# A change to a kernel

A Trainium2 kernel in raw Bass. Each change is traced through the code before it is run; then its result is given, and at the end why.

## The inputs

From the reference program:

~~~python
kernel_name = 'mk_prb_d2_jaxref_r8_0c3c84'
~~~

The reference program's inputs, by name, type and shape:

~~~text
L0_attn_x: float32 [8, 512, 128]
L0_attn_Q: float32 [64, 128, 16]
L0_attn_K: float32 [64, 128, 16]
L0_attn_V: float32 [64, 128, 16]
L0_attn_W: float32 [128, 64, 16]
L0_ffn_router_weight: float32 [32, 128]
L0_ffn_e_score_bias: float32 [32]
L0_ffn_gate_up_proj: float32 [32, 128, 128]
L0_ffn_down_proj: float32 [32, 128, 64]
L0_ffn_shared_gate_w: float32 [128, 128]
L0_ffn_shared_up_w: float32 [128, 128]
L0_ffn_shared_down_w: float32 [128, 128]
L1_attn_norm_w: float32 [128]
L1_attn_Wq: float32 [128, 128]
L1_attn_Wk: float32 [128, 64]
L1_attn_Wv: float32 [128, 64]
L1_attn_Wo: float32 [128, 128]
L1_attn_gate: float32 []
L1_attn_log_temperature: float32 []
L1_ffn_qweights: int32 [6, 128, 128]
L1_ffn_scales: float32 [6, 128, 8]
L1_ffn_biases: float32 [6, 128]
L1_ffn_lora_a: float32 [6, 32, 128]
L1_ffn_lora_b: float32 [6, 128, 32]
L1_ffn_ln_gamma: float32 [3, 128]
L1_ffn_ln_beta: float32 [3, 128]
~~~

## The kernel

This version passes the check below. Parts that the changes do not touch are left out, as marked.

~~~python
from contextlib import ExitStack
import concourse.bass as bass
from concourse import mybir
F32 = mybir.dt.float32
F32R = mybir.dt.float32r
BF16 = mybir.dt.bfloat16
I32 = mybir.dt.int32
U32 = mybir.dt.uint32
ACT = mybir.ActivationFunctionType
ALU = mybir.AluOpType
AX = mybir.AxisListType.X
P = 128
B, T, D = 8, 512, 128
TILES = T // P
H0, DQ = 16, 64
PAIRS = H0 // 2
E, I, TOPK = 32, 64, 6
UNITS = 1 + E // 2
H1, KV1, HD1 = 4, 2, 32
# ... lines 20 to 29 left out
SCALE0 = (DQ / D) / DQ
OUT0 = 1.0 / H0
G = 4
ROUNDS0 = B * PAIRS
# ... lines 34 to 40 left out
TURNS = 5
VHALVES = H0 * DQ // 512
# ... lines 43 to 48 left out
def split_matmul(nc, out, lhs, rhs, start, stop, **kw):
    (lh, ll), (rh, rl) = lhs, rhs
    nc.tensor.matmul(out, lh, rh, start=start, stop=False, **kw)
    nc.tensor.matmul(out, lh, rl, start=False, stop=False, **kw)
    return nc.tensor.matmul(out, ll, rh, start=False, stop=stop, **kw)
class Chain:
    def __init__(self, eng, sem, base):
        self.eng, self.sem, self.base, self.n = eng, sem, base, 0
    def step(self, ins):
        ins.then_inc(self.sem, 1)
        self.n += 1
        self.eng.wait_ge(self.sem, self.base + self.n)
        return self
def build(nc, a, out_dram):
    with ExitStack() as ctx:
        def sb(name, shape, dt=F32):
            return ctx.enter_context(nc.sbuf_tensor(name, shape, dt))
        def sem(name):
            return ctx.enter_context(nc.semaphore(name))
        x_all = sb("x_all", [P, B, TILES, D])
        v_all = sb("v_all", [P, TILES, H0 * DQ])
        with ExitStack() as first:
            wqkv_hi = first.enter_context(nc.sbuf_tensor("wqkv_hi", [P, 3, PAIRS, P], F32R))
            with ExitStack() as raw:
                wqkv_raw = raw.enter_context(nc.sbuf_tensor("wqkv_raw", [P, 3, PAIRS, P], F32))
            wqkv_lo = first.enter_context(nc.sbuf_tensor("wqkv_lo", [P, 3, PAIRS, P], F32R))
        pt1 = sb("pt1", [P, 2, TILES, TILES, P])
        wqkv_rest = sb("wqkv_rest", [P, 2 * 3 * PAIRS * P - 2 * TILES * TILES * P])
        with ExitStack() as raw:
            down_raw = raw.enter_context(nc.sbuf_tensor("down_raw", [P, UNITS, D], F32))
        down_lo = sb("down_lo", [P, UNITS, D], F32R)
        down_hi = sb("down_hi", [P, UNITS, D], F32R)
        with ExitStack() as raw:
# ... lines 82 to 91 stand in the diff
        wo1 = sb("wo1", [P, D])
        gate1 = sb("gate1", [P, 1])
        temp1 = sb("temp1", [P, 2])
# ... lines 95 to 100 left out
        ident = sb("ident", [P, P])
# ... lines 102 to 108 left out
        xt_hi = sb("xt_hi", [P, 2, T], F32R)
        xt_lo = sb("xt_lo", [P, 2, T], F32R)
# ... lines 111 to 121 left out
        rrow = sb("rrow", [P, 2, T])
# ... lines 123 to 125 left out
        pt = sb("pt", [P, 2, TILES, TILES, P])
# ... lines 127 to 129 left out
        rl, rexp, comb = (sb(n, [P, TILES, E]) for n in ("rl", "rexp", "comb"))
# ... lines 131 to 170 left out
        xn1 = [rows(room[g][:, 0:T]) for g in range(G)]
        ht = [room[g][:, T:2 * T] for g in range(G)]
        gt = [room[g][:, 2 * T:3 * T] for g in range(G)]
        zn = [rows(room[g][:, 3 * T:4 * T]) for g in range(G)]
        qkv1 = [rows(room[g][:, 4 * T:6 * T]) for g in range(G)]
        kn1 = [rows(room[g][:, 6 * T:7 * T]) for g in range(G)]
        y1t = [room[g][:, 7 * T:8 * T] for g in range(G)]
# ... lines 178 to 180 left out
        bank = [psum[:, i, :] for i in range(8)]
# ... lines 182 to 189 left out
                return (bank[4], bank[5]) if n % PAIRS == 0 else (bank[6], bank[5])
            return bank[6], bank[7]
        def logits_bank(b):
# ... lines 193 to 198 stand in the diff
        wqkv_loaded = [sem(f"wqkv_loaded{i}") for i in range(3)]
        router_loaded = sem("router_loaded")
        gu_loaded = sem("gu_loaded")
# ... lines 202 to 210 left out
        rw_hi_ready = sem("rw_hi_ready")
        rw_lo_ready = sem("rw_lo_ready")
# ... lines 213 to 227 left out
        rl_ready = sem("rl_ready")
# ... lines 229 to 236 left out
        qk_lo_ready = sem("qk_lo_ready")
# ... lines 238 to 244 left out
        pt_ready = sem("pt_ready")
        pt4_ready = sem("pt4_ready")
        spread_ready = sem("spread_ready")
        sums_turned = sem("sums_turned")
        rrow_ready = sem("rrow_ready")
# ... lines 250 to 253 left out
        y_divided = sem("y_divided")
# ... lines 255 to 259 left out
        y_done = sem("y_done")
        y_ready = sem("y_ready")
# ... lines 262 to 271 left out
        acc_copied = sem("acc_copied")
        acc_turned = sem("acc_turned")
        acc_done = sem("acc_done")
        x1_ready = sem("x1_ready")
        rows_done = sem("rows_done")
        rows_ready = sem("rows_ready")
# ... lines 278 to 291 left out
        f_done = sem("f_done")
        h_ready = sem("h_ready")
        ffn_done = sem("ffn_done")
        ffn_ready = sem("ffn_ready")
        stored = sem("stored")
# ... lines 297 to 311 left out
        out_v = out_dram.rearrange("b (t p) d -> b p t d", p=P)
        GROUPS = B // G
# ... lines 314 to 345 left out
        def _(sp):
            def load_x(b):
                sp.dma_start(x_all[:, b, :, :], x_v[b, :, :, :]).then_inc(x_loaded[b], 16)
            wqkv_v = a["wqkv"].rearrange("p (a b n) -> p a b n", a=3, n=P)
            load_x(0)
# ... lines 351 to 357 stand in the diff
                sp.dma_start(dst, src).then_inc(w_loaded, 16)
            for b in range(1, B):
                load_x(b)
            def store_weights(b):
                sp.wait_ge(combt_ready, b + 1)
                sp.dma_start(weights[b, :, :].rearrange("e (t q) -> (e t) q", q=P), combt).then_inc(combt_stored, 16)
                sp.wait_ge(combt_stored, 16 * (b + 1))
            def spread_weights(b, u):
                m = b * (UNITS - 1) + u - 1
                if m >= CROWS:
                    sp.wait_ge(hm_ready, m - CROWS + 1)
# ... lines 369 to 371 left out
            def store_sums(b):
                sp.wait_ge(rinv0_copied, b + 1)
                sp.dma_start(sums[b, :, :, :].rearrange("p h (t q) -> (p h t) q", q=P), rinv0_rows).then_inc(rinv0_stored, 16)
            def spread_sums0(b, p):
                n = b * PAIRS + p
                if n >= RROWS:
                    sp.wait_ge(y_divided, n - RROWS + 1)
                for h in range(2):
                    sp.dma_start(rrow0[n % RROWS][h * DQ:(h + 1) * DQ, :], sums[b, p, h, :].partition_broadcast(DQ)).then_inc(rrow0_loaded[n % RROWS], 16)
            for b in range(B):
# ... lines 382 to 386 left out
                sp.wait_ge(rinv0_stored, 16 * (b + 1))
                for u in range(2, UNITS):
# ... lines 389 to 392 left out
                    if b == 0:
                        sp.wait_ge(y_done, PAIRS)
                        if u == 2:
                            for dst, src in lora_loads:
                                sp.dma_start(dst, src).then_inc(lora_loaded, 16)
                if b == 0:
                    sp.wait_ge(hm_ready, UNITS - 1)
                    sp.wait_ge(y_divided, PAIRS)
# ... lines 401 to 410 stand in the diff
            pool.memset(mhalf[:, :], -0.5).then_inc(pool_setup, 1)
            setup.n += 1
            setup.step(pool.memset(ident[:, :], 0.0))
            pool.affine_select(out=ident[:, :], in_=ident[:, :], compare_op=ALU.not_equal, fill=1.0, base=0,
                               pattern=[[-1, P]], channel_multiplier=1).then_inc(ident_ready, 1)
            def inv_sqrt0(b):
                s = slice(b * TILES, (b + 1) * TILES)
# ... lines 418 to 428 left out
            for half in range(2):
                s = slice(half * TILES // 2, (half + 1) * TILES // 2)
                pool.wait_ge(var_ready, half + 1)
                pool.tensor_tensor(rstd[:, s], var[:, s], mhalf[:, s], ALU.pow).then_inc(rstd_ready, 1)
            causal_pieces(later0, hide0, DQ)
            pool.memset(corr[:, :, E:E + 2], GONE).then_inc(mask_ready, 1)
            def spread_sums1(n):
# ... lines 436 to 438 left out
                heads = rinv1[:, :].rearrange("p (h t) -> p t h", h=H1)
                pool.tensor_copy(spread[:, :, :].rearrange("p t (h m) -> p t h m", h=H1),
                                 heads.unsqueeze(3).to_broadcast([P, TILES, H1, HD1])).then_inc(spread_ready, 1)
            def divide_pair(b, p):
                n = b * PAIRS + p
                pool.wait_ge(rrow0_loaded[n % RROWS], 32 * (n // RROWS + 1))
                pool.wait_ge(y_ready, n + 1)
                pool.tensor_tensor(yt[:, p, :], yt[:, p, :], rrow0[n % RROWS], ALU.mult).then_inc(y_divided, 1)
            def low_part(b, u):
                pool.wait_ge(hi_ready, b * UNITS + u + 1)
                pool.tensor_tensor(hm_lo[u % 3], sg[u % 3], hm_hi[u % 3].bitcast(F32), ALU.subtract).then_inc(pool_lo_ready, 1)
            def low_values(b, pairs):
                for p in pairs:
                    pool.wait_ge(y_hi_ready, b * PAIRS + p + 1)
                    pool.tensor_tensor(y_lo[:, p, :], yt[:, p, :], y_hi[:, PAIRS - 1 - p, :].bitcast(F32), ALU.subtract).then_inc(pool_y_lo_ready, 1)
# ... lines 454 to 460 left out
            def split_w_out():
                pool.wait_ge(w_out_hi_ready, 1)
                pool.tensor_tensor(w_out_lo[:, :, :], w_out0[:, :, :], w_out_hi[:, :, :].bitcast(F32), ALU.subtract).then_inc(w_out_lo_ready, 1)
            def split_down(k):
                u = DOWN_PIECES[k]
                pool.wait_ge(down_hi_ready, k + 1)
                pool.tensor_tensor(down_lo[:, u, :], down_raw[:, u, :], down_hi[:, u, :].bitcast(F32), ALU.subtract).then_inc(down_lo_ready, 1)
# ... lines 468 to 483 left out
            def second_layer_weights():
# ... lines 485 to 490 left out
                pool.tensor_tensor(lin[:, :, :], lin[:, :, :], wf, ALU.add).then_inc(lin_ready, 1)
# ... lines 492 to 514 left out
            for q in range(GROUPS):
                n0 = q * G
                def inv_sqrt(k, g):
# ... lines 518 to 520 left out
                    pool.tensor_tensor(nmr[:, s], nmean[:, s], rstd[:, s], ALU.mult).then_inc(nmr_ready, 1)
                def add_rows1(g):
                    pool.wait_ge(tr1_done[g], q + 1)
                    pool.tensor_tensor(xn1[g], xn1[g], x_all[:, n0 + g, :, :], ALU.add).then_inc(xr_ready[g], 1)
                def inv_norms(g, half):
                    c = slice(half * TILES // 2 * (H1 + KV1), (half + 1) * TILES // 2 * (H1 + KV1))
                    pool.wait_ge(ss1_ready, n0 + g + 1)
                    pool.tensor_tensor(rn1[:, g, c], ss1[:, g, c], mhalf[:, 0:TILES // 2 * (H1 + KV1)], ALU.pow).then_inc(rn1_ready, 1)
                def norm_qk(g):
                    pool.wait_ge(rn1_ready, 2 * (n0 + g) + 2)
                    rn = rn1[:, g, :].rearrange("p (t h) -> p t h", t=TILES)
                    setup.step(pool.tensor_tensor(rn[:, :, 0:H1], rn[:, :, 0:H1], temp1[:, 1:2].unsqueeze(1).to_broadcast([P, TILES, H1]), ALU.mult))
                    qv = qkv1[g][:, :, 0:H1 * HD1].rearrange("p t (h d) -> p t h d", d=HD1)
                    kv = qkv1[g][:, :, H1 * HD1:QK].rearrange("p t (h d) -> p t h d", d=HD1)
                    pool.tensor_tensor(qv, qv, rn[:, :, 0:H1].unsqueeze(3).to_broadcast([P, TILES, H1, HD1]), ALU.mult)
                    kn_v = kn1[g].rearrange("p t (h r d) -> p t h r d", r=H1 // KV1, d=HD1)
                    for r in range(H1 // KV1):
                        last = pool.tensor_tensor(kn_v[:, :, :, r, :], kv,
                                                  rn[:, :, H1:H1 + KV1].unsqueeze(3).to_broadcast([P, TILES, KV1, HD1]), ALU.mult)
                    last.then_inc(qkn_ready, 1)
# ... lines 541 to 568 stand in the diff
                inv_sqrt(2, 0)
                inv_sqrt(2, 1)
                inv_norms(1, 1)
# ... lines 572 to 578 left out
                for g in range(G):
# ... lines 580 to 582 left out
                    if g < G - 1:
                        pool.wait_ge(rrow_ready, n0 + g + 1)
                        pool.wait_ge(y_ready, copied1(n0 + g + 1))
                        pool.tensor_tensor(y1t[g], y1t[g], rrow[:, 0, :], ALU.mult).then_inc(y_divided, 1)
        @block.scalar
        def _(act):
# ... lines 589 to 592 left out
            def high_wqkv(i):
                ab, pairs = WQKV_PIECES[i]
                act.wait_ge(wqkv_loaded[i], 16)
# ... lines 596 to 602 stand in the diff
                act.activation(xt_hi[:, 0, c], bank[4 + half][:, 0:T // 2], ACT.Copy).then_inc(xt_hi_ready, 1)
            high_wqkv(1)
            def split_gu(k):
                u = GU_PIECES[k]
                act.wait_ge(gu_loaded, 16)
                act.activation(gu_hi[:, u, :], gu_raw[:, u, :], ACT.Copy).then_inc(gu_hi_ready, 1)
            def second_layer_weights():
                act.wait_ge(w_loaded, W_LOADS)
                act.activation(wqkv1[:, :], wqkv1[:, :], ACT.Copy, scale=norm_w[:, 0:1])
                act.activation(wo1[:, :], wo1[:, :], ACT.Copy, scale=gate1[:, 0:1]).then_inc(act_setup, 1)
                act.wait_ge(lora_done, 1)
                act.activation(lora[:, 0:512], bank[4], ACT.Copy).then_inc(lora_taken, 1)
                act.activation(lora[:, 512:NLIN * D], bank[5][:, 0:NLIN * D - 512], ACT.Copy).then_inc(lora_taken, 1)
            def router_exps(b):
                act.wait_ge(rl_ready, b + 1)
                act.activation(rexp[:, :, :], rl[:, :, :], ACT.Exp).then_inc(rexp_done, 1)
            def copy_xt(b):
                act.wait_ge(tr_done, b + 2)
                act.activation(xt_hi[:, b % 2, :], bank[4], ACT.Copy).then_inc(xt_hi_ready, 1)
# ... lines 622 to 629 left out
            def take_values(b, fills):
                for f in fills:
                    t, half = f // VHALVES, f % VHALVES
                    act.wait_ge(v_done, b * FILLS + f + 1)
                    act.activation(v_all[:, t, half * 512:(half + 1) * 512], bank[4 + f % 2], ACT.Copy).then_inc(v_taken, 1)
            def round_q(n, scale):
                act.wait_ge(qk_done, n * 2 + 1)
                act.activation(qk_hi[:, n % 2, 0, :], qk_banks(n)[0], ACT.Copy, scale=scale).then_inc(qk_hi_ready, 1)
            def round_k(n):
                act.wait_ge(qk_done, n * 2 + 2)
                act.activation(qk_hi[:, n % 2, 1, :], qk_banks(n)[1], ACT.Copy).then_inc(qk_hi_ready, 1)
            def take_tile1(rnd):
                act.wait_ge(turned, turn_count(rnd, 4))
                act.activation(turned_rows(rnd)[:, :, 0:2, 1, :], bank[TURN_BANK[4]].rearrange("p (h j q) -> p h j q", h=2, q=P), ACT.Copy).then_inc(pt4_ready, 1)
            def take_sums1(n):
                act.wait_ge(sums_turned, n + 1)
                act.wait_ge(y_divided, ROUNDS0 + n)
                act.activation(rrow[:, 0, :], SUMS, ACT.Copy).then_inc(rrow_ready, 1)
            def take_sums0(b):
                act.wait_ge(rinv0_turned, b + 1)
                act.activation(rinv0_rows, SUMS[0:PAIRS * 2 * TILES, 0:P], ACT.Copy).then_inc(rinv0_copied, 1)
            def copy_y(n):
                act.wait_ge(y_done, n + 1)
                act.activation(yt[:, n % PAIRS, :], bank[6], ACT.Copy).then_inc(y_ready, 1)
            def high_part(n, u):
# ... lines 655 to 660 left out
                act.activation(hm_hi[u % 3], sg[u % 3], ACT.Copy).then_inc(hi_ready, 1)
            def high_values(b, pairs):
                for p in pairs:
                    act.wait_ge(y_divided, b * PAIRS + p + 1)
                    act.activation(y_hi[:, PAIRS - 1 - p, :], yt[:, p, :], ACT.Copy).then_inc(y_hi_ready, 1)
            def copy_acc(b):
                act.wait_ge(acc_done, b + 1)
                act.activation(acc_cols, ACC, ACT.Copy).then_inc(acc_copied, 1)
# ... lines 669 to 673 left out
            def copy_combt(b):
                act.wait_ge(combt_done, b + 1)
                act.activation(combt, bank[7][:, 0:P], ACT.Copy).then_inc(combt_ready, 1)
            def first_layer(b):
                router_exps(b)
                if b == 1:
                    act.activation(temp1[:, 1:2], temp1[:, 0:1], ACT.Exp).then_inc(act_setup, 1)
                    act.wait_ge(lora_taken, 2)
                for p in range(PAIRS):
# ... lines 683 to 692 stand in the diff
                    else:
                        copy_combt(b)
                    if p == 0:
# ... lines 696 to 704 left out
                    if b == 0 and p == len(GU_PIECES):
                        act.wait_ge(w_loaded, W_LOADS)
                        act.activation(w_out0[:, :, :], w_out0[:, :, :], ACT.Copy, scale=OUT0).then_inc(act_setup, 1)
                        act.wait_ge(act_setup, 1)
                        act.activation(w_out_hi[:, :, :], w_out0[:, :, :], ACT.Copy).then_inc(w_out_hi_ready, 1)
                    if b == 0 and p - len(GU_PIECES) - 1 in range(len(DOWN_PIECES)):
                        u = DOWN_PIECES[p - len(GU_PIECES) - 1]
                        act.activation(down_hi[:, u, :], down_raw[:, u, :], ACT.Copy).then_inc(down_hi_ready, 1)
                take_tile1(b * PAIRS + PAIRS - 1)
                for u in range(UNITS):
# ... lines 715 to 717 left out
                    if b == B - 1:
                        if u in ROWS1_AFTER:
                            act.wait_ge(y_done, ROUNDS0)
# ... lines 721 to 741 left out
            def take_ht(q, g, first=0):
                act.wait_ge(tr1_done[g], q + 1)
                act.activation(ht[g], bank[first + g], ACT.Copy).then_inc(ht_ready[g], 1)
# ... lines 745 to 757 left out
            for q in range(GROUPS):
# ... lines 759 to 819 left out
                def copy_y1(g):
                    act.wait_ge(y_done, ROUNDS0 + n0 + g + 1)
                    act.activation(y1t[g], bank[6], ACT.Copy).then_inc(y_ready, 1)
                for r in range(2 * G + 1):
# ... lines 824 to 827 left out
                    if first and g + 1 < G:
                        round_q(ROUNDS0 + n0 + g + 1, 1.0)
                    if r:
                        take_tile1(n - 1)
                    if 0 < r < 2 * G:
                        exps(n, 0)
                    if first and g + 1 < G:
# ... lines 835 to 844 stand in the diff
                            copy_y1(g - 1)
                    if 0 < r < 2 * G:
                        exps(n, 1)
                if q + 1 < GROUPS:
                    take_ht(q + 1, 1)
        @block.vector
        def _(dve):
            chain = Chain(dve, dve_chain, 0)
# ... lines 853 to 857 left out
            def variances0(b):
# ... lines 859 to 862 left out
                dve.tensor_scalar(var[:, s], mv[:, s, 1], EPS, None, ALU.add).then_inc(var_ready, 1)
# ... lines 864 to 874 left out
            def split_xt(b):
                dve.wait_ge(xt_hi_ready, b + 2)
                dve.tensor_tensor(xt_lo[:, b % 2, :], bank[4], xt_hi[:, b % 2, :].bitcast(F32), ALU.subtract).then_inc(xt_lo_ready, 1)
            def split_wqkv(i):
                ab, pairs = WQKV_PIECES[i]
                dve.wait_ge(wqkv_hi_ready, i + 1)
                dve.tensor_tensor(wqkv_lo[:, ab, pairs, :], wqkv_raw[:, ab, pairs, :], wqkv_hi[:, ab, pairs, :].bitcast(F32),
                                  ALU.subtract).then_inc(wqkv_lo_ready, 1)
            def over_experts(v):
                return v.unsqueeze(2).to_broadcast([P, TILES, E])
# ... lines 885 to 896 stand in the diff
                chain.step(dve.reciprocal(ri, sm))
                chain.step(dve.tensor_tensor(rl[:, :, :], rexp[:, :, :], over_experts(ri), ALU.mult))
                chain.step(dve.tensor_tensor(chosen, rl[:, :, :], ebias[:, :].unsqueeze(1).to_broadcast([P, TILES, E]), ALU.add))
            def route_top():
                for t in range(TILES):
                    last = dve.max(top8[:, t, :], corr[:, t, 0:E])
                chain.step(last)
                chain.step(dve.memset(top8[:, :, TOPK:8], GONE))
# ... lines 905 to 916 left out
            def route_divide():
                chain.step(dve.reciprocal(ri, sm))
                dve.tensor_tensor(comb_et, comb[:, :, :], over_experts(ri), ALU.mult).then_inc(comb_ready, 1)
            def route(b, p):
                if p == 1:
                    route_probabilities(b)
                if p == 2:
                    route_top()
                if p == 3:
                    route_mark()
                if p == 4:
                    route_weights(b)
                if p == 5:
                    route_divide()
                if p == 6 and b < B - 1:
                    stats0(b + 1)
                if p == 7 and b < B - 1:
                    variances0(b + 1)
            def rest_q(n, scale):
                dve.wait_ge(qk_hi_ready, n * 2 + 1)
                dve.scalar_tensor_tensor(qk_lo[:, n % 2, 0, :], qk_banks(n)[0], scale, qk_hi[:, n % 2, 0, :].bitcast(F32),
                                         ALU.mult, ALU.subtract).then_inc(qk_lo_ready, 1)
            def rest_k(n):
                dve.wait_ge(qk_hi_ready, n * 2 + 2)
                dve.tensor_tensor(qk_lo[:, n % 2, 1, :], qk_banks(n)[1], qk_hi[:, n % 2, 1, :].bitcast(F32), ALU.subtract).then_inc(qk_lo_ready, 1)
            def take_turned(rnd, steps):
                for s in steps:
                    dve.wait_ge(turned, turn_count(rnd, s))
                    dve.tensor_copy(turned_rows(rnd)[:, s % 2, :, 3 - s // 2, :], bank[TURN_BANK[s]].rearrange("p (j q) -> p j q", q=P)).then_inc(pt_ready, 1)
# ... lines 946 to 961 left out
            def first_variances(half):
# ... lines 963 to 965 left out
                chain.step(last)
                dve.tensor_scalar(var[:, s], mv[:, s, 1], EPS, None, ALU.add).then_inc(var_ready, 1)
            stats0(0)
            for half in range(2):
                first_variances(half)
            split_wqkv(0)
            first_norm_rows()
            for half in range(2):
                c = slice(half * T // 2, (half + 1) * T // 2)
# ... lines 975 to 981 stand in the diff
            take_logits(0)
            split_wqkv(2)
            def gate(n, u):
                dve.wait_ge(silu_done, n + 1)
                dve.tensor_tensor(sg[u % 3], sg[u % 3], UNIT_BANKS[u % 2][1], ALU.mult).then_inc(su_done, 1)
            def low_part(n, u):
                dve.wait_ge(hi_ready, n + 1)
                dve.tensor_tensor(hm_lo[u % 3], sg[u % 3], hm_hi[u % 3].bitcast(F32), ALU.subtract).then_inc(lo_ready, 1)
            def hidden(b, u):
# ... lines 991 to 993 left out
                dve.tensor_tensor(sg[u % 3], sg[u % 3], crow[:, m % CROWS, :], ALU.mult).then_inc(hm_ready, 1)
            def low_values(b, pairs):
                for p in pairs:
                    dve.wait_ge(y_hi_ready, b * PAIRS + p + 1)
                    dve.tensor_tensor(y_lo[:, p, :], yt[:, p, :], y_hi[:, PAIRS - 1 - p, :].bitcast(F32), ALU.subtract).then_inc(y_lo_ready, 1)
            def add_rows(b):
                dve.wait_ge(acc_turned, b + 1)
                x = x_all[:, b, :, :].rearrange("p t d -> p (t d)")
                dve.tensor_tensor(x, x, rows_bank(b), ALU.add).then_inc(x1_ready, 1)
            def first_layer(b):
                for p in range(PAIRS):
                    n = b * PAIRS + p
                    if p == 0:
                        row_maxima(n, 0)
                        row_maxima(n, 1)
                        rest_q(n + 1, SCALE0)
                        rest_k(n + 1)
                        row_maxima(n, 2)
                    else:
# ... lines 1013 to 1015 left out
                        if p < PAIRS - 1:
                            rest_q(n + 1, SCALE0)
# ... lines 1018 to 1028 stand in the diff
                for u in range(UNITS):
                    if u == 0:
                        take_turned(n, [3, 2])
# ... lines 1032 to 1054 left out
            def row_stats(b, src, out_sem):
# ... lines 1056 to 1063 left out
                dve.tensor_scalar(var[:, s], mv[:, s, 1], EPS, None, ALU.add).then_inc(out_sem, 1)
            def norm_rows1(n0, g):
                dve.wait_ge(x1_rstd_ready, n0 + g + 1)
                for t in range(TILES):
                    k = (n0 + g) * TILES + t
                    last = dve.tensor_scalar(xn1[g][:, t, :], x_all[:, n0 + g, t, :], mv[:, k, 0:1], rstd[:, k:k + 1], ALU.subtract, ALU.mult)
# ... lines 1070 to 1073 left out
                dve.wait_ge(lin_done, (q * BLOCKS + k) * G + g + 1)
                row_stats(q * G + g, rows(bank[g]), var1_ready)
            for g in range(G - 1):
                stats1(0, 0, g)
                if g:
                    low_values(B - 1, LAST_VECTOR_Y_LO[g - 1])
            dve.wait_ge(acc_done, B)
            norm_rows1(0, G - 1)
            for q in range(GROUPS):
                n0 = q * G
                def square_qk(g):
                    dve.wait_ge(qkv1_ready, n0 + g + 1)
                    chain.step(dve.tensor_tensor(sq1[g], qkv1[g][:, :, 0:QK], qkv1[g][:, :, 0:QK], ALU.mult))
                    chain.step(dve.tensor_reduce(ss1[:, g, :].rearrange("p (t h) -> p t h", t=TILES), sq1[g].rearrange("p t (h d) -> p t h d", d=HD1), AX, ALU.add))
                    dve.tensor_scalar(ss1[:, g, :], ss1[:, g, :], EPS_L2 * EPS_L2, None, ALU.max).then_inc(ss1_ready, 1)
                def add_hidden(k, g):
                    dve.wait_ge(f_done, (q * (BLOCKS - 1) + k) * G + g + 1)
                    dve.scalar_tensor_tensor(ht[g], bank[g], bias_col[:, 2 * k + 1:2 * k + 2], ht[g], ALU.add, ALU.add).then_inc(h_ready, 1)
                def take_ffn(g):
# ... lines 1093 to 1095 left out
                    dve.tensor_tensor(x, x, bank[g], ALU.add).then_inc(ffn_ready, 1)
# ... lines 1097 to 1129 left out
                def add_attention(g, n0=n0):
                    dve.wait_ge(rows_done, n0 + g + 1)
                    dve.tensor_tensor(x_all[:, n0 + g, :, :].rearrange("p t d -> p (t d)"), rows1_bank(g), xn1[g].rearrange("p t d -> p (t d)"),
                                      ALU.add).then_inc(rows_ready, 1)
                for r in range(2 * G + 1):
# ... lines 1135 to 1147 left out
                    if q + 1 < GROUPS and r == 2 * G:
                        dve.wait_ge(rows_ready, n0 + 2)
# ... lines 1150 to 1152 left out
                    if q == 0 and r in (3, 5):
                        b = B - 2 + r // 4
                        dve.wait_ge(x1_ready, b + 1)
                        row_stats(b, x_all[:, b, :, :], x1_var_ready)
                    if q + 1 < GROUPS and r == 2 * G - 1:
                        dve.wait_ge(rows_ready, n0 + 1)
                        norm_rows1(n0 + G, 0)
                    if 0 < r < 2 * G:
                        row_maxima(n, 2)
                    if r == 1 or first and 0 < g < G - 1:
                        rest_k(ROUNDS0 + n0 + g + 1)
# ... lines 1164 to 1169 stand in the diff
                    stats1(q + 1, 0, 0)
                dve.wait_ge(y_done, ROUNDS0 + n0 + G)
                dve.wait_ge(rrow_ready, n0 + G)
                dve.tensor_tensor(y1t[G - 1], bank[6], rrow[:, 0, :], ALU.mult).then_inc(y_divided, 1)
                if q + 1 < GROUPS:
                    stats1(q + 1, 0, 1)
                add_attention(G - 1)
                if q + 1 < GROUPS:
                    dve.wait_ge(rows_ready, n0 + G)
# ... lines 1179 to 1181 left out
        def _(pe):
            mm = nc.tensor.matmul
            K = dict(skip_group_check=True)
# ... lines 1185 to 1199 left out
            def project_qk(n, which):
                x, p = n // PAIRS % 2, n % PAIRS
                for i in which:
                    rb = qk_banks(n)[i]
                    split_matmul(nc, rb, (wqkv_hi[:, i, p, :], wqkv_lo[:, i, p, :]), (xt_hi[:, x, :], xt_lo[:, x, :]), True, True).then_inc(qk_done, 1)
            def project_values(b, fills):
                for f in fills:
                    t, half = f // VHALVES, f % VHALVES
                    if f >= 2:
                        pe.wait_ge(v_taken, b * FILLS + f - 1)
                    else:
                        pe.wait_ge(qk_lo_ready, b * PAIRS * 2 + f + 1)
# ... lines 1212 to 1215 left out
                    split_matmul(nc, bank[4 + f % 2], (xt_hi[:, b % 2, c], xt_lo[:, b % 2, c]), w, True, True).then_inc(v_done, 1)
            ROWS0 = [slice(0, DQ), slice(DQ, 2 * DQ)]
            def score_products(rnd, c, buf, head_rows):
                hi, lo = qk_hi[:, buf, :, :], qk_lo[:, buf, :, :]
# ... lines 1220 to 1297 left out
            def unit_down(b, u):
# ... lines 1299 to 1305 left out
                split_matmul(nc, ACC, (down_hi[:, u, :], down_lo[:, u, :]), (hm_hi[u % 3], hm_lo[u % 3]), u == 0, False, **K).then_inc(down_done, 1)
# ... lines 1307 to 1325 left out
            def turn_rows(q, g, first=0):
                pe.wait_ge(row1_ready[g], q + 1)
                transpose_rows(bank[first + g], xn1[g]).then_inc(tr1_done[g], 1)
# ... lines 1329 to 1331 left out
            def first_batch_rows():
                for t in range(TILES):
                    pe.wait_ge(row_ready, t + 1)
                    last = nc.tensor.transpose(bank[4 + t // 2][:, t % 2 * P:(t % 2 + 1) * P], xn[:, t, :], ident[:, :])
# ... lines 1336 to 1338 left out
            def router_logits(b):
                pe.wait_ge(xt_lo_ready, b + 2)
                if b:
                    pe.wait_ge(rinv0_copied, b)
                if b == 0:
# ... lines 1344 to 1350 stand in the diff
                nc.tensor.transpose(bank[7][:, 0:P], rexp[:, :, :].rearrange("p t e -> p (t e)"), ident[:, :]).then_inc(combt_done, 1)
            def score0(n, c):
                score_chunk(n, c, n % 2, ROWS0)
            def first_chunks(b):
                n = b * PAIRS
                pe.wait_ge(qk_lo_ready, n * 2 + 2)
                if b:
                    pe.wait_ge(su_done, b * UNITS)
                score0(n, 0)
            def slot(n, head):
# ... lines 1361 to 1363 left out
                    head()
                    return
                if p == 1:
# ... lines 1367 to 1374 stand in the diff
                score0(n, 0)
# ... lines 1376 to 1383 stand in the diff
                    if b:
                        turn_acc(b - 1)
                turn_step(n - 1, 3)
                turn_step(n - 1, 2)
                score_rest(n, n % 2, ROWS0)
                if p < PAIRS - 1:
                    pe.wait_ge(qk_lo_ready, (n + 1) * 2 + 1)
                elif b:
                    pe.wait_ge(x1_ready, b)
                weigh_pair(n - 1)
            def first_head(b):
                if b:
                    project_out(b - 1, 0)
                    unit_down(b - 1, UNITS - 3)
                    project_out(b - 1, 1)
# ... lines 1399 to 1407 stand in the diff
                score0(b * PAIRS, 2)
                if b:
                    project_out(b - 1, 3).then_inc(acc_done, 1)
            def units(b):
# ... lines 1412 to 1421 left out
                pe.wait_ge(y_ready, n)
                weigh_pair(n)
                turn_sums0(b)
                for u in range(2, UNITS):
                    project_unit(b, u)
                    if b < B - 1:
# ... lines 1428 to 1431 left out
                        if u == QK_AFTER:
                            pe.wait_ge(y_ready, n + 1)
                            pe.wait_ge(rl_ready, b + 2)
                            project_qk((b + 1) * PAIRS, range(2))
                        if b == 0 and u == LORA_AFTER:
                            pe.wait_ge(qk_lo_ready, PAIRS * 2 + 2)
# ... lines 1438 to 1440 left out
                    elif u in TURN1_AFTER:
# ... lines 1442 to 1444 left out
                        if g == 2:
                            pe.wait_ge(y_ready, ROUNDS0)
# ... lines 1447 to 1486 left out
            for q in range(GROUPS):
                n0 = q * G
                def turn_q(g):
                    pe.wait_ge(qkn_ready, n0 + g + 1)
                    transpose_rows(bank[6], qkv1[g][:, :, 0:H1 * HD1]).then_inc(qk_done, 1)
                def turn_k(g):
                    transpose_rows(bank[7], kn1[g]).then_inc(qk_done, 1)
                def weigh_batch(g):
# ... lines 1495 to 1500 stand in the diff
                        pe.wait_ge(qkv1_ready, n0 + g)
                    elif q == 0:
                        pe.wait_ge(acc_copied, B)
                    else:
                        pe.wait_ge(y_divided, ROUNDS0 + n0)
                        pe.wait_ge(rows_ready, n0 - 1)
                    o = psum[:, 6:8, :].rearrange("p b n -> p (b n)")
                    for t in range(TILES):
                        last = mm(o[:, t * QKV1:(t + 1) * QKV1], ht[g][:, t * P:(t + 1) * P], wqkv1[:, :], start=True, stop=True)
                    last.then_inc(qkv1_done, 1)
                def turn_norm(k, g):
# ... lines 1512 to 1514 left out
                    elif k:
                        pe.wait_ge(gt_ready, (q * BLOCKS + k - 1) * G + g + 3)
                    elif q and g:
                        pe.wait_ge(rrow_ready, n0)
                    transpose_rows(bank[4 + g % 2], zn[g]).then_inc(znt_done, 1)
                def lin_out(k, g):
                    pe.wait_ge(gt_ready, (q * BLOCKS + k) * G + g + 1)
                    if k < BLOCKS - 1:
                        mm(bank[g], lin[:, 2 * k + 1, :], gt[g], start=True, stop=True).then_inc(f_done, 1)
                        return
# ... lines 1525 to 1531 stand in the diff
                if q == 0:
                    project_out(B - 1, 1)
                    turn_norm(0, 1)
# ... lines 1535 to 1543 stand in the diff
                    lin_out(0, 0)
                    turn_norm(0, 1)
                    turn_rows(q, 3)
# ... lines 1547 to 1550 left out
                lin_out(0, 1)
# ... lines 1552 to 1577 left out
                lin_out(2, 0)
                lin_out(2, 1)
                turn_norm(2, 2)
                turn_norm(2, 3)
                def output_rows(g, n0=n0):
                    pe.wait_ge(rrow_ready, n0 + g + 1)
                    pe.wait_ge(y_divided, ROUNDS0 + n0 + g + 1)
                    for t in range(TILES):
# ... lines 1586 to 1591 stand in the diff
                    score_chunk(ROUNDS0 + n0 * 2 + r, c, (n0 + r // 2) % 2, head_rows1(r))
                pe.wait_ge(qk_lo_ready, (ROUNDS0 + n0) * 2 + 2)
                for g in range(2):
# ... lines 1595 to 1597 left out
                lin_out(2, 2)
                lin_out(2, 3)
                pe.wait_ge(exp_done, exp_count(ROUNDS0 + n0 * 2, 0))
                score1(0, 2)
                for r in range(2 * G + 1):
# ... lines 1603 to 1606 left out
                    if q == 0 and r == 2:
                        pe.wait_ge(qk_lo_ready, (ROUNDS0 + n0 + 1) * 2 + 2)
                        turn_acc(B - 1)
                    if first and 0 < g < G - 1:
                        pe.wait_ge(y_ready, copied1(n0 + g - 1))
                        turn_q(g + 1)
                    if 0 < r < 2 * G:
                        pe.wait_ge(qk_lo_ready, (ROUNDS0 + n0 + g) * 2 + 2)
# ... lines 1615 to 1618 left out
                    if first and 0 < g < G - 1:
                        if g > 1:
                            pe.wait_ge(rows_ready, n0 + g - 1)
# ... lines 1622 to 1637 left out
                    if r == 2 * G and q + 1 < GROUPS:
                        turn_rows(q + 1, 1)
                    if first and g:
                        turn_sums1(n0 + g - 1)
                        if g + 1 < G:
# ... lines 1643 to 1655 stand in the diff
    import numpy as _np
    import concourse.bacc as _bacc
    from concourse import mybir as _mybir
# ... lines 1659 to 1662 left out
    gu = g["L0_ffn_gate_up_proj"].reshape(E // 2, 2, 2, I, D)
    gu = gu.transpose(4, 0, 2, 1, 3).reshape(D, E // 2, 2 * P)
    shared = _np.concatenate([g["L0_ffn_shared_gate_w"], g["L0_ffn_shared_up_w"]], 0).T.reshape(D, 1, 2 * P)
# ... lines 1666 to 1699 left out
~~~

## The check

Each version is built for the chip and then run in the instruction-level simulator with its race detector on. The run must end, and the outputs must be finite and agree with the reference within bounds. A version can fail by a data race, a semaphore race, a deadlock, NaN or inf, wrong values, a read of memory that it has not written, or a refusal by the build. The simulator fills memory that was never written with NaN and refuses most reads of bytes that still belong to an earlier tile.

## Change 1, to the kernel above

~~~diff
--- before.py
+++ after.py
@@ -82,10 +82,10 @@
             w_out0 = raw.enter_context(nc.sbuf_tensor("w_out0", [P, PAIRS, D], F32))
         w_out_lo = sb("w_out_lo", [P, PAIRS, D], F32R)
         w_out_hi = sb("w_out_hi", [P, PAIRS, D], F32R)
-        rw_hi = sb("rw_hi", [P, E], F32R)
         with ExitStack() as raw:
-            rw_raw = raw.enter_context(nc.sbuf_tensor("rw_raw", [P, E], F32))
-        rw_lo = sb("rw_lo", [P, E], F32R)
+            rw_raw = raw.enter_context(nc.sbuf_tensor("rw_raw", [P, 2 * E], F32))[:, E:2 * E]
+        rw = sb("rw", [P, 2 * E], F32R)
+        rw_hi, rw_lo = rw[:, 0:E], rw[:, E:2 * E]
         ebias = sb("ebias", [P, E])
         wqkv1 = sb("wqkv1", [P, QKV1])
         norm_w = sb("norm_w", [P, 1])
@@ -193,6 +193,8 @@
             return bank[5] if b else bank[7]
         def rows1_bank(g):
             return bank[3] if g == G - 1 else bank[7]
+        def last_banks(half):
+            return (bank[0], bank[2]) if half else (bank[6], bank[3])
         def copied1(n):
             return ROUNDS0 + n - n // G
         x_loaded = [sem(f"x_loaded{i}") for i in range(B)]
@@ -351,7 +353,7 @@
             for i, (ab, pairs) in enumerate(WQKV_PIECES):
                 sp.dma_start(wqkv_raw[:, ab, pairs, :], wqkv_v[:, ab, pairs, :]).then_inc(wqkv_loaded[i], 16)
                 if i == 0:
-                    sp.dma_start(rw_raw[:, :], a["router"]).then_inc(router_loaded, 16)
+                    sp.dma_start(rw_raw, a["router"]).then_inc(router_loaded, 16)
                     sp.dma_start(ebias[:, :], a["ebias"].partition_broadcast(P)).then_inc(router_loaded, 16)
             sp.dma_start(gu_raw[:, :, :], a["gu"]).then_inc(gu_loaded, 16)
             for dst, src in late_loads:
@@ -401,10 +403,14 @@
                     for dst, src in w1_loads:
                         sp.dma_start(dst, src).then_inc(w1_loaded, 16)
                     sp.wait_ge(lin_ready, 1)
-            for b in range(B):
+            for b in range(B - 1):
                 sp.wait_ge(rows_ready, b + 1)
                 sp.dma_start(out_v[b, :, :, :], x_all[:, b, :, :]).then_inc(stored, 16)
-            sp.wait_ge(stored, 16 * B)
+            for half in range(2):
+                t = slice(half * TILES // 2, (half + 1) * TILES // 2)
+                sp.wait_ge(rows_ready, B + half)
+                sp.dma_start(out_v[B - 1, :, t, :], x_all[:, B - 1, t, :]).then_inc(stored, 16)
+            sp.wait_ge(stored, 16 * (B + 1))
         @block.gpsimd
         def _(pool):
             setup = Chain(pool, pool_setup, 0)
@@ -541,28 +547,30 @@
                 if q == 0:
                     low_values(B - 1, LAST_POOL_Y_LO[0])
                 inv_sqrt(0, 0)
+                if q:
+                    add_rows1(0)
                 inv_sqrt(0, 1)
                 if q == 0:
                     low_values(B - 1, LAST_POOL_Y_LO[1])
+                if q:
+                    add_rows1(1)
                 inv_sqrt(0, 2)
-                add_rows1(1)
                 if q == 0:
+                    for g in range(3):
+                        add_rows1(g)
                     inv_sqrt(0, 3)
                     inv_norms(0, 0)
                     inv_sqrt(1, 0)
                     inv_norms(0, 1)
                 else:
+                    add_rows1(2)
                     inv_norms(0, 0)
                     inv_sqrt(0, 3)
                     inv_norms(0, 1)
                     inv_sqrt(1, 0)
-                    add_rows1(2)
                 inv_sqrt(1, 1)
                 norm_qk(0)
                 inv_sqrt(1, 2)
-                if q == 0:
-                    add_rows1(2)
-                add_rows1(0)
                 inv_sqrt(1, 3)
                 inv_norms(1, 0)
                 add_rows1(3)
@@ -596,7 +604,7 @@
                 act.activation(wqkv_hi[:, ab, pairs, :], wqkv_raw[:, ab, pairs, :], ACT.Copy).then_inc(wqkv_hi_ready, 1)
             high_wqkv(0)
             act.wait_ge(router_loaded, 32)
-            act.activation(rw_hi[:, :], rw_raw[:, :], ACT.Copy).then_inc(rw_hi_ready, 1)
+            act.activation(rw_hi, rw_raw, ACT.Copy).then_inc(rw_hi_ready, 1)
             for half in range(2):
                 c = slice(half * T // 2, (half + 1) * T // 2)
                 act.wait_ge(tr_done, half + 1)
@@ -683,10 +691,13 @@
                     n = b * PAIRS + p
                     if p == 0:
                         exps(n, 0)
-                    if p < PAIRS - 1:
+                    if p < 2:
                         round_q(n + 1, SCALE0)
                     if p:
                         take_tile1(n - 1)
+                    if 1 < p < PAIRS - 1:
+                        round_q(n + 1, SCALE0)
+                    if p:
                         exps(n, 0)
                     if p < PAIRS - 1:
                         round_k(n + 1)
@@ -835,10 +846,9 @@
                         round_k(ROUNDS0 + n0 + g + 1)
                     if 0 < r < 2 * G:
                         exps(n, 2)
-                    if r == 2 * G:
+                    if r == 2 * G and q + 1 < GROUPS:
                         load_table(ACT.Gelu)
-                        if q + 1 < GROUPS:
-                            take_ht(q + 1, 0)
+                        take_ht(q + 1, 0)
                     if first and g:
                         take_sums1(n0 + g - 1)
                         if g < G:
@@ -885,12 +895,14 @@
             sm, ri = route_sum[:, 0, :], route_sum[:, 1, :]
             chosen = corr[:, :, 0:E]
             def take_logits(b):
-                lg = logits_bank(b)[:, 0:TILES * E].rearrange("p (t e) -> p t e", e=E)
+                lg = logits_bank(b)[:, 0:TILES * 2 * E].rearrange("p (t s e) -> p t s e", s=2, e=E)
                 dve.wait_ge(logits_done, b + 1)
-                chain.step(dve.tensor_reduce(sm, lg, AX, ALU.max, negate=True))
                 if b:
                     dve.wait_ge(rinv0_stored, 16 * b)
-                dve.tensor_tensor(rl[:, :, :], lg, over_experts(sm), ALU.add).then_inc(rl_ready, 1)
+                chain.step(dve.tensor_copy(rl[:, :, :], lg[:, :, 1, :]))
+                chain.step(dve.tensor_tensor(rl[:, :, :], rl[:, :, :], lg[:, :, 0, :], ALU.add))
+                chain.step(dve.tensor_reduce(sm, rl[:, :, :], AX, ALU.max, negate=True))
+                dve.tensor_tensor(rl[:, :, :], rl[:, :, :], over_experts(sm), ALU.add).then_inc(rl_ready, 1)
             def route_probabilities(b):
                 dve.wait_ge(rexp_done, b + 1)
                 chain.step(dve.tensor_reduce(sm, rexp[:, :, :], AX, ALU.add))
@@ -975,7 +987,7 @@
                 dve.wait_ge(xt_hi_ready, half + 1)
                 dve.tensor_tensor(xt_lo[:, 0, c], bank[4 + half][:, 0:T // 2], xt_hi[:, 0, c].bitcast(F32), ALU.subtract).then_inc(xt_lo_ready, 1)
             dve.wait_ge(rw_hi_ready, 1)
-            dve.tensor_tensor(rw_lo[:, :], rw_raw[:, :], rw_hi[:, :].bitcast(F32), ALU.subtract).then_inc(rw_lo_ready, 1)
+            dve.tensor_tensor(rw_lo, rw_raw, rw_hi.bitcast(F32), ALU.subtract).then_inc(rw_lo_ready, 1)
             split_wqkv(1)
             rest_q(0, SCALE0)
             rest_k(0)
@@ -1018,11 +1030,11 @@
                         elif b:
                             add_rows(b - 1)
                         take_turned(n - 1, [3, 2])
+                        route(b, p)
                         row_maxima(n, 2)
                         if p < PAIRS - 1:
                             rest_k(n + 1)
                         row_maxima(n, 1)
-                    route(b, p)
                 n = b * PAIRS + PAIRS - 1
                 take_turned(n, range(0, 2))
                 invert_sums(n)
@@ -1164,6 +1176,17 @@
                     if 0 < r < 2 * G:
                         row_maxima(n, 1)
                 add_attention(G - 2)
+                if q + 1 == GROUPS:
+                    dve.wait_ge(rrow_ready, n0 + G)
+                    halves = [slice(h * T // 2, (h + 1) * T // 2) for h in range(2)]
+                    for h, c in enumerate(halves):
+                        dve.wait_ge(y_done, ROUNDS0 + n0 + G + h)
+                        dve.tensor_tensor(y1t[G - 1][:, c], last_banks(h)[0][:, c], rrow[:, 0, c], ALU.mult).then_inc(y_divided, 1)
+                    x, past = (v.rearrange("p t d -> p (t d)") for v in (x_all[:, B - 1, :, :], xn1[G - 1]))
+                    for h, c in enumerate(halves):
+                        dve.wait_ge(rows_done, n0 + G + h)
+                        dve.tensor_tensor(x[:, c], last_banks(h)[1][:, c], past[:, c], ALU.add).then_inc(rows_ready, 1)
+                    break
                 if q + 1 < GROUPS:
                     dve.wait_ge(rows_ready, n0 + G - 1)
                     norm_rows1(n0 + G, G - 2)
@@ -1344,7 +1367,9 @@
                     pe.wait_ge(rw_lo_ready, 1)
                 for t in range(TILES):
                     c = slice(t * P, (t + 1) * P)
-                    last = split_matmul(nc, logits_bank(b)[:, t * E:(t + 1) * E], (xt_hi[:, b % 2, c], xt_lo[:, b % 2, c]), (rw_hi[:, :], rw_lo[:, :]), True, True)
+                    o = 2 * t * E
+                    mm(logits_bank(b)[:, o:o + 2 * E], xt_hi[:, b % 2, c], rw[:, :], start=True, stop=False, **K)
+                    last = mm(logits_bank(b)[:, o:o + E], xt_lo[:, b % 2, c], rw_hi, start=False, stop=True, **K)
                 last.then_inc(logits_done, 1)
             def turn_weights(b):
                 pe.wait_ge(comb_ready, b + 1)
@@ -1367,8 +1392,7 @@
                     pe.wait_ge(qk_lo_ready, n * 2 + 2)
                 turn_step(n - 1, 0)
                 turn_step(n - 1, 1)
-                if p < PAIRS - 1:
-                    pe.wait_ge(y_ready, n - 1) if p > 1 else pe.wait_ge(qk_lo_ready, n * 2 + 1)
+                if p == 1:
                     project_qk(n + 1, [0])
                 pe.wait_ge(qk_lo_ready, n * 2 + 2)
                 pe.wait_ge(exp_done, exp_count(n - 1, 2))
@@ -1376,8 +1400,10 @@
                 turn_step(n - 1, 4)
                 if p == 1:
                     pe.wait_ge(acc_copied, b) if b else pe.wait_ge(rl_ready, 1)
-                if p < PAIRS - 1:
                     project_qk(n + 1, [1])
+                elif p < PAIRS - 1:
+                    pe.wait_ge(y_ready, n - 1)
+                    project_qk(n + 1, range(2))
                 else:
                     turn_weights(b)
                     pe.wait_ge(y_ready, n - 1)
@@ -1399,9 +1425,9 @@
                     unit_down(b - 1, UNITS - 2)
                     unit_down(b - 1, UNITS - 1)
                 first_chunks(b)
+                score0(b * PAIRS, 1)
                 if b:
                     project_out(b - 1, 2)
-                score0(b * PAIRS, 1)
                 pe.wait_ge(v_taken, (b + 1) * FILLS)
                 project_qk(b * PAIRS + 1, range(2))
                 pe.wait_ge(exp_done, exp_count(b * PAIRS, 0))
@@ -1495,6 +1521,24 @@
                     v1 = (H1 + KV1) * HD1
                     weigh_values(bank[6], ROUNDS0 + (n0 + g) * 2 + 1,
                                  [((pt, pt1)[j][:, h, :, :, :], lambda k, c=v1 + j * HD1: qkv1[g][:, k, c:c + HD1]) for j in range(2) for h in range(2)], HD1)
+                def weigh_last(g):
+                    v1 = (H1 + KV1) * HD1
+                    rnd = ROUNDS0 + (n0 + g) * 2 + 1
+                    pe.wait_ge(pt4_ready, rnd + 1)
+                    pe.wait_ge(pt_ready, (rnd + 1) * (TURNS - 1))
+                    heads = [((pt, pt1)[j][:, h, :, :, :], v1 + j * HD1) for j in range(2) for h in range(2)]
+                    for half in range(2):
+                        Y = last_banks(half)[0]
+                        for k in range(2 * half + 2):
+                            lo, hi = max(k, 1, 2 * half), 2 * half + 2
+                            for i, (rows_t, c) in enumerate(heads):
+                                last = mm(Y[i * HD1:(i + 1) * HD1, lo * P:hi * P], qkv1[g][:, k, c:c + HD1], rows_t[:, k, lo:hi, :].rearrange("p t q -> p (t q)"),
+                                          start=(k == 0), stop=(k == 2 * half + 1), tile_position=(0, i * HD1), **K)
+                        if half == 0:
+                            for i, (rows_t, c) in enumerate(heads):
+                                last = mm(Y[i * HD1:(i + 1) * HD1, 0:P], qkv1[g][:, 0, c:c + HD1], rows_t[:, 3, 2, :], start=False, stop=True,
+                                          tile_position=(0, i * HD1), **K)
+                        last.then_inc(y_done, 1)
                 def project_qkv(g):
                     pe.wait_ge(ht_ready[g], q + 1)
                     if g:
@@ -1525,7 +1569,7 @@
                     mm(bank[g], bias_on[0:96, :], bias_bf[0:96, NLIN - 1, :].unsqueeze(1).to_broadcast([96, TILES, D]), start=True, stop=False, **K)
                     for t in range(TILES):
                         c = slice(t * P, (t + 1) * P)
-                        mm(bank[g][:, c], ht[g][:, c], ident[:, :], start=False, stop=False, **K)
+                        mm(bank[g][:, c], ht[g][:, c], ident[:, :], is_transpose=True, start=False, stop=False, **K)
                         last = mm(bank[g][:, c], gt[g][:, c], lin[:, NLIN - 1, :], start=False, stop=True, **K)
                     last.then_inc(ffn_done, 1)
                 turn_norm(0, 0)
@@ -1535,9 +1579,9 @@
                     project_out(B - 1, 2)
                     turn_norm(0, 2)
                     project_out(B - 1, 3).then_inc(acc_done, 1)
+                    lin_out(0, 0)
                     turn_rows(q, 3)
                     project_qkv(0)
-                    lin_out(0, 0)
                     lin_in(q, 0, 3)
                 else:
                     project_qkv(0)
@@ -1586,6 +1630,13 @@
                         c = slice(t * P, (t + 1) * P)
                         last = mm(rows1_bank(g)[:, c], y1t[g][:, c], wo1[:, :], start=True, stop=True)
                     last.then_inc(rows_done, 1)
+                def last_rows(g):
+                    for half in range(2):
+                        pe.wait_ge(y_divided, ROUNDS0 + n0 + g + 1 + half)
+                        for t in range(2 * half, 2 * half + 2):
+                            c = slice(t * P, (t + 1) * P)
+                            last = mm(last_banks(half)[1][:, c], y1t[g][:, c], wo1[:, :], start=True, stop=True)
+                        last.then_inc(rows_done, 1)
                 def head_rows1(r):
                     return [slice((2 * (r % 2) + h) * HD1, (2 * (r % 2) + h + 1) * HD1) for h in range(2)]
                 def score1(r, c):
@@ -1643,13 +1694,13 @@
                             pe.wait_ge(qk_lo_ready, (ROUNDS0 + n0 + g + 1) * 2 + 1)
                         if r == 2 * G and q + 1 < GROUPS:
                             lin_in(q + 1, 0, 0)
-                        weigh_batch(g - 1)
+                        weigh_batch(g - 1) if n0 + g < B else weigh_last(g - 1)
                     if not first and g:
                         output_rows(g - 1)
                 if q + 1 < GROUPS:
                     turn_rows(q + 1, 2)
                     lin_in(q + 1, 0, 1)
-                output_rows(G - 1)
+                output_rows(G - 1) if q + 1 < GROUPS else last_rows(G - 1)
                 if q + 1 < GROUPS:
                     lin_in(q + 1, 0, 2)
 def kernel(**inputs):
~~~

### Trace

1. The diff in order.
 - `rw_hi`/`rw_lo` become halves of `rw` [P, 64]; `rw_raw` becomes the upper half of a 64-wide tensor under it.
 - `last_banks(half)`: (6, 3), then (0, 2).
 - SP: router load target; batch 7 stored in two halves, `stored` to 144.
 - Pool: `add_rows1` calls move.
 - ACT: `rw_hi` operand; `round_q` after `take_tile1` for p > 1; last Gelu table load dropped.
 - DVE: `take_logits` sums two columns sets; `rw_lo` operand; `route` earlier; last group ends in halves with a `break`.
 - PE: router matmuls; `project_qk` in one piece for p > 1; `score0(.., 1)` before `project_out(b - 1, 2)`; `weigh_last`, `last_rows`; `is_transpose=True` in the last linear; `lin_out(0, 0)` earlier for q = 0.

2. Router weights. The raw stack closes before `rw` is allocated, so `rw` lies on `rw_raw`'s bytes. Does a write to `rw_hi` destroy raw data? The DMA fills columns 32:64 only; `rw_hi` is 0:32. `rw_lo` is 32:64, written in place by the DVE after `pe`-independent wait `dve.wait_ge(rw_hi_ready, 1)`, so ACT has read the raw bytes. The in-place subtraction uses the same 4-byte elements. PE waits `rw_lo_ready`, which comes after `rw_hi_ready`. Each half is written as F32R before the first matmul. Width is 64 columns, as before (32 + 32).

3. Router sums. For t = 0, o = 0: columns 0:64 get xt_hi·[rw_hi | rw_lo], then xt_lo·rw_hi is added on 0:32. t = 3: o = 192, ending at 256, inside a 512-column bank. Does the next tile's `start=True` ruin the earlier one? The Trainium skill's PSUM page says it clears written-bits of the bank, not data, and tile t is already finished; within a tile no other start intervenes. The same three products result.

4. `take_logits`. The view [p, t, 2, 32] matches o = 2tE. The `rinv0_stored` wait now stands before the first write of `rl`. Copy, add, maximum are each `chain.step`, so each same-engine dependency waits. Each instruction has at most one PSUM input. `rl_ready` still follows the last PSUM read.

5. PE slot, p = 1: the dropped wait is `qk_lo_ready, n * 2 + 1`. Is bank 6 protected for `project_qk(n + 1, [0])`? The line in the p = 1 branch, `pe.wait_ge(qk_lo_ready, n * 2 + 2)`, is stronger. p = 2 to 6: `y_ready, n - 1` moves to just before both projections, so the Y bank is still taken first. p = 7 keeps its branch.

6. Does the new order cycle? For p = 3, ACT does `take_tile1(n - 1)`, needing PE step 4, then `round_q(n + 1)`. PE reaches step 4 after steps 0, 1, `exp_done` of n - 1 and `score0(n, 0)`, all fed by work placed earlier. Projection then needs `y_ready` n - 1; the old PE order needed it before the old `round_q`, so its copy is earlier on ACT. The DVE's `take_turned(n - 1, [3, 2])` follows `rest_q`, and PE issues those steps after the projection. No cycle appears in printed lines; lines 1013 to 1015 are left out.

7. `route(b, p)` moves ahead of `row_maxima(n, 2)`. Its p = 1 wait, `rexp_done`, is served by `router_exps(b)` at the head of ACT's batch. `comb_ready` at p = 5 still precedes `turn_weights` at p = 7.

8. `score0(.., 1)` before `project_out`: `first_chunks` has already waited `su_done, b * UNITS` for the unit banks. The score's inner lines are left out; the passing order had nothing between them that feeds a score.

9. Pool. For q = 0, `add_rows1(0..2)` precede `inv_sqrt(0, 3)`. Each waits `tr1_done[g]`; rows 0 to 2 are turned during the last batch's units (`elif u in TURN1_AFTER`). For q = 1, rows 1 and 2 are visibly turned in the previous group; row 0's call is left out. `add_rows1(3)` does not move.

10. `lin_out(0, 0)` now precedes `turn_rows(q, 3)`. Can its `gt_ready` depend on row 3? Its own source is `turn_norm(0, 0)`, already issued. It would block if ACT took row 3's `ht`, or the result of `project_qkv(0)`, before the first `gt`; that order, lines 759 to 819, is left out. Bank 0's reader is done once `gt` exists.

11. `weigh_last`, reached at r = 8, g = 4, n0 = 4, as 8 < B is false. Half 0, bank 6: k = 0 and k = 1 on columns 128:256, then slot [3, 2] on 0:128 with `start=False`. Is that slot tile 0? Tile 2 never needs key 3, and `lo = max(k, 1, ..)` never reads tile 0 elsewhere; the packing is consistent, though its writer is left out. Those bits were cleared by k = 0's start, so it overwrites. Half 1, bank 0: k = 0, 1, 2 on 256:512, k = 3 on 384:512. Heads lie in separate 32-row quadrants.

12. Are banks 0, 2, 3 free? `weigh_last` waits `pt4_ready, rnd + 1` and `pt_ready, (rnd + 1) * 4`, so the last scores were exponentiated and turned, and the turned copies read. `SUMS` seems to be bank 5, from `rinv0_copied` before logits in bank 5 and `rrow_ready` before `turn_norm` there; its definition is left out. DVE reads bank 6 while PE writes bank 0, and bank 3 while PE writes bank 2: never the same bank.

13. Counts. `y_done`: ROUNDS0 + 8, then + 9. `y_divided` has Pool and DVE increments: can two DVE halves stand in for the seventh, which is Pool's? The DVE waits `rrow_ready` 8, and `take_sums1(7)` waits `y_divided` ROUNDS0 + 7 first, so no. PE then waits + 8 and + 9. `rows_done` and `rows_ready` go to 8 and 9; SP waits exactly those, and 7 + 2 stores give 144. Columns 0:256 are tiles 0 and 1. The `break` skips only the replaced ending. The skipped Gelu table load fed nothing later.

14. `is_transpose=True` with `start=False`. Bias stands in `bank[g]` from `start=True`; if the transpose overwrote it, the output would lose the bias. The skill's statement that a transpose never accumulates is limited to 1- and 2-byte elements; `ident` is F32, and that page has an fp32 transpose set the bits, as a matmul does. The operand order matches `nc.tensor.transpose`: `ht` first, identity second. Accumulation is the implied reading, though not stated outright.

15. Weighing. No printed line gives a certain fault. The riskiest access is the accumulating fp32 transpose; next, the earlier `lin_out(0, 0)`, whose ACT order is unseen. The new writes to banks 0 and 2 are closed by `pe.wait_ge(pt_ready, (rnd + 1) * (TURNS - 1))`. The forecast is a pass, with wrong values as the main alternative.

Verdict before the run: it passes the check (chance of passing: 75 in 100).

### Result

The version failed with a data race.

~~~text
RaceCondition: Single-core race (core 0)
READ(v_all) without proper synchronization with prior op WRITE(v_all) which is DVE instruction #1453, but this READ is only synchronized with DVE instructions through #1452.
Prior Instruction I-7279 : DVE TensorScalarPtr wait:S[f_done]>=1 out=[dt.float32@v_all_set+512:[[4096, 128], [1, 512]]] in=[dt.float32@psum_set:[[4096, 128], [1, 512]], dt.float32@bias_col_set+1:[[6, 128], [1, 1]], dt.float32@v_all_set+512:[[4096, 128], [1, 512]]] op0=AluOpType.add reverse0=False op1=AluOpType.add reverse1=False apply_transpose=False is_tensor_scalar_addr=False is_scalar_tensor_tensor=True is_tensor_tensor_scan=False negate_second_output=False  update:S[h_ready]++1
Current Instruction I-16045 :  PE Matmult wait:S[acc_copied]>=8 out=[dt.float32@psum_set+3072:[[4096, 128], [1, 256]]] in=[dt.float32@wqkv1_set:[[256, 128], [1, 256]], dt.float32@v_all_set+512:[[4096, 128], [1, 128]]] start_tensor_calc=True stop_tensor_calc=True tile_size=(128, 128) tile_position=(0, 0) 
~~~

## Trying a fix

The PE read is the first matmul of `project_qkv(0)`: it waits `acc_copied` >= 8, writes offset 3072, bank 6, and reads `ht[0]` at `v_all` offset 512. The prior DVE write is `add_hidden(0, 0)`, which waits `f_done` >= (0 + 0) * 4 + 0 + 1 = 1 and adds into `ht[0]` in place. That `f_done` comes from `lin_out(0, 0)`. The change issues it before `project_qkv(0)`, so the DVE may overwrite `ht[0]` before or during the projection. Step 10 looked only at `gt_ready`. The projection needs the old `ht[0]`, so a PE wait on `h_ready` would order the pair but give wrong values. The repair must put the read before the `f_done` increment; PE order then protects it. The `else` branch already has that order.

~~~diff
--- before.py
+++ after.py
@@ -1580,7 +1580,7 @@
                     turn_norm(0, 2)
                     project_out(B - 1, 3).then_inc(acc_done, 1)
-                    lin_out(0, 0)
                     turn_rows(q, 3)
                     project_qkv(0)
+                    lin_out(0, 0)
                     lin_in(q, 0, 3)
                 else:
~~~

With `lin_out(0, 0)` after `project_qkv(0)`, the `f_done` increment follows the four reads of `ht[0]` on the PE, so `add_hidden(0, 0)` cannot start early. The passing kernel had this order, and no count or allocation moves. The remaining risk is a later fault that the race hid: the accumulating fp32 transpose in the last linear, or the banks of `weigh_last` and `last_rows`. A pass is the likelier outcome. Chance of passing: 82 in 100.

The patched version passed the check.

The pass confirms that issuing `lin_out(0, 0)` behind `project_qkv(0)` cures the race; the patched version was not run on a chip. It gives up one move of the change: `lin_out(0, 0)` ahead of `turn_rows(q, 3)`. Two statements are too strong. Step 10 did not look "only at `gt_ready`"; it also checked bank 0's reader. "The repair must" is false: a DVE wait on `qkv1_done` in `add_hidden` would order the pair too.

## Why change 1 failed

An in-place update may start only after every read of the old value. `add_hidden` takes its start from `f_done` alone, and nothing on the DVE waits there for the projection. Before the change, PE's queue supplied that order: the Trainium skill's TensorE page says that matmuls start and complete in program order.

A chip would be exposed too: the Trainium skill says that the engines run in parallel and synchronise only through semaphores. The projection could take rows to which the hidden term was already added (not run).

The trace in hindsight. Step 10 went wrong. It stopped at the right move, but asked only whether `gt_ready` could block and whether bank 0 was free. It never followed the increment that the moved call makes.

The printed lines answer that: `mm(bank[g], lin[:, 2 * k + 1, :], gt[g], start=True, stop=True).then_inc(f_done, 1)`, then the in-place `ht[g], ALU.add, ALU.add).then_inc(h_ready, 1)`. They show the hazard; the DVE lines that call `add_hidden` are left out, and it is the report that shows that no earlier wait on the DVE held the write back.

Step 15 ranked this move second, but for an ACT order that could block; a lost ordering between PE and DVE was not considered. It put first the transpose of step 14, which the patched version keeps and passes; that settles nothing about the chip.

The recounts in steps 3, 11 and 13 hold against the printed code.

To carry over. When a producer moves earlier on an engine's queue, follow the semaphore it increments to each instruction it releases, and check whether that instruction overwrites an operand, or uses a result, of work the producer has now overtaken, and whether another wait still orders the two.
